# A change to a kernel

A Trainium2 kernel in raw Bass. Each change is traced through the code before it is run; then its result is given, and at the end why.

## The inputs

From the reference program:

~~~python
kernel_name = 'mk_conv_seq_d1_conv_nchw16_5d5294'
~~~

The reference program's inputs, by name, type and shape:

~~~text
x: float32 [16, 16, 197, 768]
L0_conv_down_w: float32 [192, 768]
L0_conv_down_b: float32 [192]
L0_conv_ldw_w: float32 [192, 1, 3, 3]
L0_conv_lpw_w: float32 [192, 192]
L0_conv_lnorm_g: float32 [192]
L0_conv_lnorm_b: float32 [192]
L0_conv_tdw_w: float32 [192, 1, 3]
L0_conv_tpw_w: float32 [192, 192]
L0_conv_tmlp_w1: float32 [384, 192]
L0_conv_tmlp_b1: float32 [384]
L0_conv_tmlp_w2: float32 [192, 384]
L0_conv_tmlp_b2: float32 [192]
L0_conv_tnorm_g: float32 [192]
L0_conv_tnorm_b: float32 [192]
L0_conv_attn_in_w: float32 [576, 192]
L0_conv_attn_in_b: float32 [576]
L0_conv_attn_out_w: float32 [192, 192]
L0_conv_attn_out_b: float32 [192]
L0_conv_aproj_w: float32 [192, 192]
L0_conv_aproj_b: float32 [192]
L0_conv_anorm_g: float32 [192]
L0_conv_anorm_b: float32 [192]
L0_conv_gate_w1: float32 [192, 384]
L0_conv_gate_b1: float32 [192]
L0_conv_gate_w2: float32 [576, 192]
L0_conv_gate_b2: float32 [576]
L0_conv_up_w: float32 [768, 192]
L0_conv_up_b: float32 [768]
L0_conv_cls_w: float32 [768, 192]
L0_conv_cls_b: float32 [768]
~~~

## The kernel

This version passes the check below. Parts that the changes do not touch are left out, as marked.

~~~python
from contextlib import ExitStack
import concourse.bass as bass
from concourse import mybir
F32 = mybir.dt.float32
U32 = mybir.dt.uint32
ACT = mybir.ActivationFunctionType
ALU = mybir.AluOpType
AX = mybir.AxisListType
B, T, SIDE, C, A = 16, 16, 14, 768, 192
HW = SIDE * SIDE
PT = 2 * HW
HA = A // 2
KC = C // 128
PAIRS = T // 2
NPAIR = B * PAIRS
HID = 2 * A
KH = HID // 128
TOPK, HEADS = 8, 4
DH = A // HEADS
NANC = T * TOPK
EPS = 1e-5
PITCH = SIDE + 1
FP = PITCH * PITCH
GUARD = PITCH + 1
ROWS = 2 * SIDE + 1
SPAN = ROWS * PITCH
# ... lines 27 to 40 left out
NSETUP = 2 * A + 2 * HID
CHAIN = {
# ... lines 43 to 49 left out
def after(engine, clip, step):
    steps = CHAIN[engine]
    return clip * len(steps) + (steps.index(step) + 1)
def build(nc, xp, xcls, wdown, w96, wsetup, wcls, w2, aout, v96, v48, v128, consts, out, outcls):
    ds = bass.ds
    with ExitStack() as ctx:
        def sb(name, shape, dt=F32):
            return ctx.enter_context(nc.sbuf_tensor(name, shape, dt))
        def sem(name):
            return ctx.enter_context(nc.semaphore(name))
        WD = sb("WD", [128, KC, A])
        W = sb("W", [HA, NW96])
        W1P = sb("W1P", [HA, 2, HID])
        W2 = sb("W2", [128, KH, A])
        AOUT = sb("AOUT", [DH, HEADS, A])
        VA = sb("VA", [HA, NV96])
        VH = sb("VH", [DH, 3, HEADS])
        VP = sb("VP", [128, KH + 2 * KC])
        CST = sb("CST", [128, 2, 128])
        ONES = sb("ONES", [HA, 128])
        EPSC = sb("EPSC", [HA, 1])
        WARM = sb("WARM", [HA, 1])
        WM = sb("WM", [128, 8])
# ... lines 73 to 78 left out
        LPW, UP, AIN = wt("lpw", A), wt("up", C), wt("attn_in", 3 * A)
        APR, GW1, GW2 = wt("aproj", A), wt("gate1", A), wt("gate2", 3 * A)
        LDW = vec("ldw").rearrange("p (h k) -> p h k", k=9)
        TDW = vec("tdw").rearrange("p (h k) -> p h k", k=3)
        IDENT, MASK = CST[:, 0, :], CST[:, 1, :]
        XA = sb("XA", [128, KC, PT])
        XC = sb("XC", [128, KC, PT])
        PH = sb("PH", [HA, 2, GUARD + 4 * FP + 2])
        DL = sb("DL", [HA, 2, T + 2, HW])
        NRM = sb("NRM", [HA, 4, PAIRS, PT])
        CV = sb("CV", [HA, 2, 2 * FP])
        TV = sb("TV", [HA, 2, PT])
        GL = sb("GL", [HA, 2, PT])
        H1 = sb("H1", [128, KH, PT])
        AD = sb("AD", [HA, 2, PT])
        PD = sb("PD", [HA, 2, 2, PT])
        ADS = sb("ADS", [HA, PT])
        SQ = sb("SQ", [HA, 2, PT])
        SQS = sb("SQS", [HA, 2, PT])
        RY = sb("RY", [HA, 2, PT])
        RT = sb("RT", [HA, 2, PT])
        FT = sb("FT", [HA, 2, PT])
        FU = sb("FU", [HA, 2, 2, PT])
        FS = sb("FS", [HA, 2, B * T])
        MX = sb("MX", [1, 2, TOPK])
        IDN = sb("IDN", [1, 2 * TOPK], U32)
        IDX = sb("IDX", [1, 2 * PAIRS, 2 * TOPK], U32)
        DPS = sb("DPS", [HA, 2, 2, PAIRS])
        G = sb("G", [HA, 2, 2, NANC])
        TOK = sb("TOK", [HA, 2, NANC])
        QH = sb("QH", [DH, HEADS, NANC])
        KHD = sb("KHD", [DH, HEADS, NANC])
        VV = sb("VV", [NANC, A])
        S = sb("S", [NANC, HEADS, NANC])
        ST = sb("ST", [NANC, HEADS, NANC])
        SM = sb("SM", [NANC, 3, HEADS])
        OH = sb("OH", [DH, HEADS, NANC])
        A1 = sb("A1", [HA, 2, NANC])
        A2 = sb("A2", [HA, 2, NANC])
        XCN = sb("XCN", [HA, 2, NANC])
        ASQ = sb("ASQ", [HA, 2, NANC])
        AY = sb("AY", [HA, NANC])
        AT = sb("AT", [HA, NANC])
        Z = sb("Z", [HA, 2, NANC])
        GIN = sb("GIN", [HA, 4])
        GH = sb("GH", [HA, 2])
        GT = sb("GT", [HA, 6])
        GM = sb("GM", [HA, 2])
        GG = sb("GG", [HA, 6])
        GB = sb("GB", [HA, 6])
        GC = sb("GC", [HA, 2])
        PS = ctx.enter_context(nc.psum_tensor("PS", [128, 8, 512], F32))
# ... lines 131 to 141 left out
        delta_ready = sem("delta_ready")
# ... lines 143 to 153 left out
        local_out = sem("local_out")
# ... lines 155 to 158 left out
        w2_done = sem("w2_done")
        trans_out = sem("trans_out")
# ... lines 161 to 170 left out
        scattered = sem("scattered")
# ... lines 172 to 176 left out
        chain_dve = sem("chain_dve")
# ... lines 178 to 183 left out
        WEIGHT_LOADS = 10
# ... lines 185 to 187 left out
        HK = KC // 2
        def halves(bank, n=PT, p=HA):
# ... lines 190 to 202 left out
        def _(sp):
# ... lines 204 to 221 left out
            AHEAD = PAIRS + 2
# ... lines 223 to 244 left out
        def _(pe):
            setup = XC[0:HA].rearrange("p k n -> p (k n)")
            TPW = setup[:, 0:2 * A].rearrange("p (h c) -> p h c", h=2)
# ... lines 248 to 264 left out
            def down_start(s):
                pe.wait_ge(h_ready, KH * s)
            def down_blocks(s, blocks):
                for k in blocks:
                    if k % HK == 0:
                        pe.wait_ge(xa_loaded[k // HK], 16 * s + 16)
                    for m in range(2):
                        mm = nc.tensor.matmul(PS[0:HA, m, 0:PT], WD[:, k, HA * m:HA * m + HA], XA[:, k, :],
                                              start=(k == 0), stop=(k == KC - 1))
                    if k % HK == HK - 1:
                        mm.then_inc(xa_used, 1)
            def down(s):
                down_start(s)
                down_blocks(s, range(KC))
            def local(s):
                pe.wait_ge(conv_gelu, 2 * s + 2)
                pe.wait_ge(trans_out, 2 * s + 1)
                for m in range(2):
                    for h in range(2):
                        mm = nc.tensor.matmul(PS[0:HA, 2 + m, 0:PT], LPW[:, h, HA * m:HA * m + HA], GL[:, h, :],
                                              start=(h == 0), stop=(h == 1))
                mm.then_inc(lpw_done, 1)
            def salience(s):
                pe.wait_ge(abs_summed, s + 1)
                pe.wait_ge(newton_a, s)
                nc.tensor.matmul(PS[0:1, 7, 0:PT], ONES[:, 0:1], ADS[:], start=True, stop=True).then_inc(sal_ready, 1)
            def hidden(s, blocks=range(KH), with_a=True):
                if blocks[0] == 0:
                    pe.wait_ge(tconv_gelu, s + 1)
                    if with_a:
                        pe.wait_ge(ph_ready, 2 * s + 4)
                    pe.wait_ge(newton_a, s + 1)
                for m in blocks:
                    for h in range(2):
                        mm = nc.tensor.matmul(PS[:, (0, 1, 6)[m], 0:PT], W1P[:, h, 128 * m:128 * m + 128], TV[:, h, :],
                                              start=(h == 0), stop=(h == 1))
                    mm.then_inc(w1_done, 1)
            def transition(s):
                pe.wait_ge(local_out, s + 1)
                for k in range(KH):
                    pe.wait_ge(h_ready, KH * s + (KH + k + 1))
                    for m in range(2):
                        mm = nc.tensor.matmul(PS[0:HA, 2 + m, 0:PT], W2[:, k, HA * m:HA * m + HA], H1[:, k, :],
                                              start=(k == 0), stop=(k == KH - 1))
                mm.then_inc(w2_done, 1)
            def stats(s, with_a=True):
                for n in range(2):
                    pe.wait_ge(sq_summed, 2 * s + (n + 2))
                    if n and with_a:
                        pe.wait_ge(topk_step, 5 * s + 10)
                    mm = nc.tensor.matmul(PS[0:HA, 6 + n, 0:PT], ONES[:, 0:HA], SQS[:, n, :], start=True, stop=True)
                mm.then_inc(stats_done, 1)
            def up_block(k, m):
                pe.wait_ge(resid, KC * k + (m + 1))
                for h in range(2):
                    mm = nc.tensor.matmul(PS[:, 4 + m % 2, 0:PT], UP[:, h, 128 * m:128 * m + 128],
                                          FU[:, k & 1, h, :], start=(h == 0), stop=(h == 1))
                mm.then_inc(up_done, 1)
            def up(k):
                pe.wait_ge(scattered, k + 2)
                for m in range(KC):
                    up_block(k, m)
            def up_after_chain(k, c):
                pe.wait_ge(scattered, k + 2)
                for m, step in ((0, "gate2"), (1, "newton1")):
                    pe.wait_ge(chain_dve, after("dve", c, step))
                    up_block(k, m)
                for m in range(2, KC):
                    up_block(k, m)
            def heads(c):
                if not isinstance(c, int) or c:
                    pe.wait_ge(resid, KC * PAIRS * c - (KC - 2))
                pe.wait_ge(chain_dve, after("dve", c, "tok"))
                for part in range(2):
                    for hd in range(HEADS):
                        col = part * A + hd * DH
                        for h in range(2):
                            mm = nc.tensor.matmul(PS[0:DH, 4 + part, hd * NANC:(hd + 1) * NANC], AIN[:, h, col:col + DH],
                                                  TOK[:, h, :], start=(h == 0), stop=(h == 1))
                mm.then_inc(chain_pe, 1)
            def values(c):
                pe.wait_ge(chain_dve, after("dve", c, "q"))
                for h in range(2):
                    mm = nc.tensor.matmul(PS[:, 4, 0:A], TOK[:, h, :], AIN[:, h, 2 * A:3 * A], start=(h == 0), stop=(h == 1))
                mm.then_inc(chain_pe, 1)
            def scores(c):
                pe.wait_ge(chain_dve, after("dve", c, "k"))
                for hd in range(HEADS):
                    mm = nc.tensor.matmul(PS[:, 5, hd * NANC:(hd + 1) * NANC], QH[:, hd, :], KHD[:, hd, :], start=True, stop=True)
                mm.then_inc(chain_pe, 1)
            def turn(c):
                pe.wait_ge(chain_act, after("act", c, "v"))
                pe.wait_ge(chain_dve, after("dve", c, "prob"))
                for hd in range(HEADS):
                    mm = nc.tensor.transpose(PS[:, 4, hd * NANC:(hd + 1) * NANC], S[:, hd, :], IDENT)
                mm.then_inc(chain_pe, 1)
            def mix(c):
                pe.wait_ge(chain_dve, after("dve", c, "turned"))
                for hd in range(HEADS):
                    mm = nc.tensor.matmul(PS[0:DH, 5, hd * NANC:(hd + 1) * NANC], VV[:, hd * DH:(hd + 1) * DH], ST[:, hd, :],
                                          start=True, stop=True)
                mm.then_inc(chain_pe, 1)
            def attn_out(c):
                pe.wait_ge(chain_dve, after("dve", c, "mixed"))
                for m in range(2):
                    for hd in range(HEADS):
                        mm = nc.tensor.matmul(PS[0:HA, 4, m * NANC:(m + 1) * NANC], AOUT[:, hd, HA * m:HA * m + HA],
                                              OH[:, hd, :], start=(hd == 0), stop=(hd == HEADS - 1))
                mm.then_inc(chain_pe, 1)
            def anchors(c):
                pe.wait_ge(chain_dve, after("dve", c, "out"))
                for m in range(2):
                    for h in range(2):
                        mm = nc.tensor.matmul(PS[0:HA, 5, m * NANC:(m + 1) * NANC], APR[:, h, HA * m:HA * m + HA],
                                              A1[:, h, :], start=(h == 0), stop=(h == 1))
                mm.then_inc(chain_pe, 1)
            def mean_gate1(c):
                pe.wait_ge(chain_dve, after("dve", c, "ap_scaled"))
                for h in range(2):
                    nc.tensor.matmul(PS[0:HA, 4, 0:NANC], ONES[:, 0:HA], A2[:, h, :], start=(h == 0), stop=(h == 1))
                for m in range(2):
                    for q in range(4):
                        mm = nc.tensor.matmul(PS[0:HA, 4, 256 + m:257 + m], GW1[:, q, HA * m:HA * m + HA],
                                              GIN[:, q:q + 1], start=(q == 0), stop=(q == 3))
                mm.then_inc(chain_pe, 1)
            def anchor_var(c):
                pe.wait_ge(chain_act, after("act", c, "square"))
                for h in range(2):
                    mm = nc.tensor.matmul(PS[0:HA, 5, 0:NANC], ONES[:, 0:HA], ASQ[:, h, :], start=(h == 0), stop=(h == 1))
                mm.then_inc(chain_pe, 1)
            def gate2(c):
                pe.wait_ge(chain_act, after("act", c, "gelu"))
                for q in range(6):
                    for h in range(2):
                        mm = nc.tensor.matmul(PS[0:HA, 4, 300 + q:301 + q], GW2[:, h, HA * q:HA * q + HA], GH[:, h:h + 1],
                                              start=(h == 0), stop=(h == 1))
                mm.then_inc(chain_pe, 1)
            def upper_half(s):
                local(s - 1)
                hidden(s - 1, (0,))
                salience(s)
                hidden(s - 1, (1, 2))
                transition(s - 1)
            def first_pair(b):
                s, c = b * PAIRS, b - 1
                down_start(s)
                down_blocks(s, (0, 1, 2))
                heads(c)
                down_blocks(s, (3,))
                values(c)
                scores(c)
                down_blocks(s, (4, 5))
                turn(c)
                stats(s - 2)
                mix(c)
                local(s - 1)
                attn_out(c)
                hidden(s - 1, (0,))
                anchors(c)
                salience(s)
                hidden(s - 1, (1, 2))
                mean_gate1(c)
                transition(s - 1)
                anchor_var(c)
                gate2(c)
            def other_pairs(b):
                with pe.Fori(1, PAIRS) as j:
                    s = b * PAIRS + j
                    k = s - (PAIRS + 1)
                    down_start(s)
                    down_blocks(s, (0, 1))
                    pe.wait_ge(scattered, k + 2)
                    for m in range(4):
                        up_block(k, m)
                        if m == 1:
                            stats(s - 2)
                        if m < 3:
                            down_blocks(s, (m + 2,))
                    down_blocks(s, (5,))
                    up_block(k, 4)
                    up_block(k, 5)
                    upper_half(s)
            down(0)
            salience(0)
# ... lines 449 to 451 left out
                down(j)
                stats(j - 2)
                upper_half(j)
            first_pair(1)
            with pe.Fori(2, B) as b:
                other_pairs(b - 1)
                first_pair(b)
                up_after_chain((b - 1) * PAIRS - 1, b - 1)
            other_pairs(B - 1)
            s, c = NPAIR, B - 1
            heads(c)
            values(c)
            scores(c)
            stats(s - 2, False)
            turn(c)
            local(s - 1)
            mix(c)
            hidden(s - 1, (0, 1, 2), False)
            attn_out(c)
            transition(s - 1)
            anchors(c)
            mean_gate1(c)
            stats(s - 1, False)
            anchor_var(c)
            gate2(c)
            up_after_chain(s - PAIRS - 1, c)
            with pe.Fori(NPAIR - PAIRS, NPAIR) as k:
                up(k)
            pe.wait_ge(cls_loaded, 32)
            pe.wait_ge(cls_mean, 1)
            WC = XC[0:HA].rearrange("p k n -> p (k n)")[:, 0:2 * C].rearrange("p (h n) -> p h n", h=2)
            for m in range(KC):
                pe.wait_ge(resid, KC * NPAIR + 2)
                if m >= 2:
                    pe.wait_ge(cls_out, m - 1)
# ... lines 487 to 491 left out
        def _(act):
# ... lines 493 to 498 left out
            def take_ph(s, j):
                act.wait_ge(xa_used, 2 * s + 4)
                hold(act, delta_ready, 2 * s)
                for h in range(2):
                    nc.scalar.activation(window(PH, h, ph_base(j & 1)),
                                         PS[0:HA, h, 0:PT].rearrange("p (f r c) -> p f r c", f=2, c=SIDE),
                                         ACT.Identity, bias=vec("down_b")[:, h:h + 1]).then_inc(ph_ready, 1)
            def take_abs(s, b, j):
                act.wait_ge(delta_ready, 2 * s + 2)
                hold(act, abs_summed, s)
                for h in range(2):
                    nc.scalar.activation(AD[:, h, :], DL[:, h, ds(2 * j + 1, 2), :].rearrange("p f n -> p (f n)"), ACT.Abs,
                                         accum_out=DPS[:, h, b & 1, ds(j, 1)]).then_inc(abs_ready, 1)
            def take_local(s, j):
                act.wait_ge(lpw_done, s + 1)
                hold(act, fused, s + 1)
                nc.scalar.activation(NRM[:, 0:2, j, :], halves(2), ACT.Identity).then_inc(local_out, 1)
                act.wait_ge(local_out, s + 1)
                hold(act, sq_summed, 2 * s + 1)
                nc.scalar.activation(SQ[:], NRM[:, 0:2, j, :], ACT.Square).then_inc(sq_ready, 1)
            def tconv_gelu_of(s):
                act.wait_ge(tconv_taps, 6 * s + 6)
                nc.scalar.activation(TV[:], TV[:], ACT.Gelu).then_inc(tconv_gelu, 1)
            def hidden_gelus(s):
                act.wait_ge(w2_done, s + 1)
                for m in range(KH):
                    act.wait_ge(w1_done, KH * s + (m + 2))
                    nc.scalar.activation(H1[:, m, :], PS[:, (0, 1, 6)[m], 0:PT], ACT.Gelu,
                                         bias=VP[:, m:m + 1]).then_inc(h_ready, 1)
            def take_transition(s, j):
                hold(act, w2_done, s + 2)
                for h in range(2):
                    nc.scalar.activation(NRM[:, 2 + h, j, :], PS[0:HA, 2 + h, 0:PT], ACT.Identity,
                                         bias=vec("mlp_b2")[:, h:h + 1]).then_inc(trans_out, 1)
                act.wait_ge(trans_out, 2 * s + 3)
                hold(act, sq_summed, 2 * s + 2)
                nc.scalar.activation(SQ[:], NRM[:, 2:4, j, :], ACT.Square).then_inc(sq_ready, 1)
            def conv_gelus(s):
                act.wait_ge(conv_taps, 18 * s + 18)
                act.wait_ge(lpw_done, s)
                for h in range(2):
                    nc.scalar.activation(GL[:, h, :].rearrange("p (f r c) -> p f r c", f=2, c=SIDE),
                                         window(CV, h, 0), ACT.Gelu).then_inc(conv_gelu, 1)
            def gelu_table():
                nc.scalar.activation(WARM[:], EPSC[:], ACT.Gelu)
            def rsqrts(s):
                act.wait_ge(stats_done, s + 2)
                act.wait_ge(normed, s + 1)
                act.wait_ge(normed_trans, s + 1)
                nc.scalar.activation(RY[:], halves(6), ACT.Abs_reciprocal_sqrt, bias=EPSC[:]).then_inc(rs_first, 1)
                act.wait_ge(rs_first, s + 1)
                nc.scalar.activation(RT[:], RY[:], ACT.Square).then_inc(rs_square, 1)
# ... lines 551 to 555 left out
            def take_values(c):
                act.wait_ge(chain_pe, after("pe", c, "v"))
                nc.scalar.activation(VV[:], PS[:, 4, 0:A], ACT.Identity).then_inc(chain_act, 1)
            def attn_exp(c):
                act.wait_ge(chain_dve, after("dve", c, "shifted"))
                nc.scalar.activation(S[:], S[:], ACT.Exp).then_inc(chain_act, 1)
            def anchor_squares(c):
                act.wait_ge(chain_dve, after("dve", c, "centred"))
                nc.scalar.activation(ASQ[:], XCN[:], ACT.Square).then_inc(chain_act, 1)
            def gate_gelu(c):
                act.wait_ge(chain_dve, after("dve", c, "gate1"))
                nc.scalar.activation(GH[:], GH[:], ACT.Gelu).then_inc(chain_act, 1)
            def gate_exp(c):
                act.wait_ge(chain_dve, after("dve", c, "gshift"))
                nc.scalar.activation(GT[:], GT[:], ACT.Exp).then_inc(chain_act, 1)
            def anchor_rsqrt(c):
                act.wait_ge(chain_pe, after("pe", c, "var"))
                nc.scalar.activation(AY[:], PS[0:HA, 5, 0:NANC], ACT.Abs_reciprocal_sqrt, bias=EPSC[:]).then_inc(chain_act, 1)
                act.wait_ge(chain_act, after("act", c, "rsqrt"))
                nc.scalar.activation(AT[:], AY[:], ACT.Square).then_inc(chain_act, 1)
            def first_pair(b):
                s, c = b * PAIRS, b - 1
                take_values(c)
                attn_exp(c)
                take_ph(s, 0)
                rsqrts(s - 2)
                conv_gelus(s - 1)
                take_abs(s, b, 0)
                tconv_gelu_of(s - 1)
                take_local(s - 1, PAIRS - 1)
                hidden_gelus(s - 1)
                anchor_squares(c)
                gate_gelu(c)
                take_transition(s - 1, PAIRS - 1)
                gate_exp(c)
                anchor_rsqrt(c)
                act.wait_ge(chain_dve, after("dve", c, "const2"))
                weigh(s - PAIRS, 0)
            def pair(s, b, j):
                take_ph(s, j)
                conv_gelus(s - 1)
                take_abs(s, b, j)
                tconv_gelu_of(s - 1)
                take_local(s - 1, j - 1)
                hidden_gelus(s - 1)
                take_transition(s - 1, j - 1)
            def other_pairs(b):
                with act.Fori(1, PAIRS) as j:
                    s = b * PAIRS + j
                    weigh(s - PAIRS, j)
                    rsqrts(s - 2)
                    gelu_table()
                    pair(s, b, j)
# ... lines 609 to 625 left out
            take_local(s - 1, PAIRS - 1)
            hidden_gelus(s - 1)
            take_transition(s - 1, PAIRS - 1)
            anchor_squares(c)
            gate_gelu(c)
            rsqrts(s - 1)
            gate_exp(c)
            anchor_rsqrt(c)
            act.wait_ge(chain_dve, after("dve", c, "const2"))
            with act.Fori(0, PAIRS) as j:
                weigh(NPAIR - PAIRS + j, j)
        @block.gpsimd
        def _(pool):
# ... lines 639 to 644 left out
            def sum_abs(s):
                pool.wait_ge(abs_ready, 2 * s + 2)
                pool.wait_ge(sal_ready, s)
                nc.gpsimd.tensor_tensor(ADS[:], AD[:, 0, :], AD[:, 1, :], ALU.add).then_inc(abs_summed, 1)
            def sum_squares(s, n):
                pool.wait_ge(sq_ready, 2 * s + (n + 1))
                pool.wait_ge(stats_done, s + 1)
                nc.gpsimd.tensor_tensor(SQS[:, n, :], SQ[:, 0, :], SQ[:, 1, :], ALU.add).then_inc(sq_summed, 1)
            def tokens(k):
                for f in range(2):
# ... lines 655 to 675 left out
            def first_pair(b):
                s = b * PAIRS
                sum_abs(s)
                sum_squares(s - 1, 0)
                norm_transition(s - 2, PAIRS - 2)
                gather(s, b, 0)
                sum_squares(s - 1, 1)
                scatter(s - PAIRS, 0)
            def other_pairs(b):
                with pool.Fori(1, PAIRS) as j:
                    s = b * PAIRS + j
                    scatter(s - PAIRS, j)
                    sum_abs(s)
                    sum_squares(s - 1, 0)
                    norm_transition(s - 2, (j + (PAIRS - 2)) & (PAIRS - 1))
                    gather(s, b, j)
                    sum_squares(s - 1, 1)
# ... lines 693 to 716 left out
        def _(dve):
# ... lines 718 to 740 left out
            def delta(s, b, j):
                dve.wait_ge(ph_ready, 2 * s + 2)
                here = ph_base(j & 1)
                before = here if isinstance(j, int) and j == 0 else ph_base(1 - (j & 1)) + FP
                for f, prev in ((0, before), (1, here)):
                    v.tensor_tensor(DL[:, :, ds(2 * j + 1 + f, 1), :].rearrange("p h f (r c) -> p h (f r) c", c=SIDE),
                                    frame2(PH, here + f * FP), frame2(PH, prev), ALU.subtract).then_inc(delta_ready, 1)
            def anchor_source(s, j):
                dve.wait_ge(gathered, s)
                for f in range(2):
                    dve.wait_ge(delta_ready, 2 * s + (f + 1))
                    v.tensor_tensor(PD[:, s & 1, :, f * HW:(f + 1) * HW].rearrange("p h (r c) -> p h r c", c=SIDE),
                                    frame2(PH, ph_base(j & 1) + f * FP),
                                    DL[:, :, ds(2 * j + 1 + f, 1), :].rearrange("p h f (r c) -> p h (f r) c", c=SIDE),
                                    ALU.add).then_inc(ph_delta, 1)
            def tconv(s, j, taps, with_a=True):
                for k in taps:
                    if k == 0:
                        dve.wait_ge(w1_done, KH * s + 1)
                        dve.wait_ge(delta_ready, 2 * s + 2)
                    if k == 2 and with_a:
                        dve.wait_ge(delta_ready, 2 * s + 4)
                    for h in range(2):
                        src = DL[:, h, ds(2 * j + k, 2), :].rearrange("p f n -> p (f n)")
                        if k == 0:
# ... lines 766 to 770 left out
                        tap.then_inc(tconv_taps, 1)
            def conv_taps_of(s, j, first, last):
                for step in range(first, last):
                    k, h = step // 2, step % 2
                    src = rows(PH, h, ph_base(j & 1) + (k // 3 - 1) * PITCH + (k % 3 - 1))
                    dst = rows(CV, h, 0)
                    if k == 0:
                        if h == 0:
                            dve.wait_ge(conv_gelu, 2 * s)
                        tap = v.tensor_scalar(dst, src, LDW[:, h, 0:1], None, ALU.mult)
                    else:
                        dve.wait_ge(conv_taps, 18 * s + (step - 1))
                        tap = v.scalar_tensor_tensor(out=dst, in0=src, scalar=LDW[:, h, k:k + 1], in1=dst,
                                                     op0=ALU.mult, op1=ALU.add)
                    tap.then_inc(conv_taps, 1)
            def frame_sums(k):
                dve.wait_ge(scattered, k + 2)
                v.tensor_reduce(FS[:, :, ds(2 * k, 2)], FU[:, k & 1, :, :].rearrange("p h (f n) -> p h f n", f=2), AX.X, ALU.add).then_inc(frames_summed, 1)
            def residual(k, m):
                dve.wait_ge(up_done, KC * k + (m + 1 + 2 * KC))
                if m % HK == 0:
                    dve.wait_ge(xc_loaded[m // HK], 16 * k + 16)
                v.scalar_tensor_tensor(out=XC[:, m, :], in0=PS[:, 4 + m % 2, 0:PT], scalar=VP[:, KH + m:KH + m + 1],
                                       in1=XC[:, m, :], op0=ALU.add, op1=ALU.add).then_inc(resid, 1)
            def topk(s):
                hold(dve, sal_ready, s + 1)
                for f in range(2):
                    sal = PS[0:1, 7, f * HW:(f + 1) * HW]
                    v.max(MX[:, f, :], sal).then_inc(topk_step, 1)
                for f in range(2):
                    sal = PS[0:1, 7, f * HW:(f + 1) * HW]
                    hold(dve, topk_step, 5 * s + 2)
                    v.max_index(IDN[:, f * TOPK:(f + 1) * TOPK], MX[:, f, :], sal).then_inc(topk_step, 1)
                dve.wait_ge(topk_step, 5 * s + 4)
                v.tensor_copy(IDX[0:1, s & (2 * PAIRS - 1), :], IDN[:]).then_inc(topk_step, 1)
            def fuse(k, j):
                dve.wait_ge(up_done, KC * k + KC)
                dve.wait_ge(frames_summed, k + 1)
                for h in range(2):
                    dve.wait_ge(weighted, 2 * k + (h + 1))
                    last = v.scalar_tensor_tensor(out=FU[:, k & 1, h, :], in0=NRM[:, h, j, :], scalar=GG[:, h:h + 1],
                                                  in1=FT[:, h, :], op0=ALU.mult, op1=ALU.add)
                last.then_inc(fused, 1)
            def newton_start(s):
                dve.wait_ge(rs_square, s + 1)
                v.scalar_tensor_tensor(out=RT[:], in0=halves(6), scalar=EPSC[:], in1=RT[:],
                                       op0=ALU.add, op1=ALU.mult).then_inc(newton_a, 1)
            def newton_end(s, j):
                dve.wait_ge(newton_a, s + 2)
                v.tensor_scalar(RT[:], RT[:], -0.5, 1.5, ALU.mult, ALU.add).then_inc(newton_b, 1)
                dve.wait_ge(newton_b, s + 1)
                v.tensor_tensor(RY[:], RY[:], RT[:], ALU.mult).then_inc(newton_c, 1)
                dve.wait_ge(newton_c, s + 1)
                at = NRM[:, 0:2, j, :]
                v.tensor_tensor(at, at, RY[:, 0:1, :].to_broadcast([HA, 2, PT]), ALU.mult).then_inc(normed, 1)
            def link(instruction, c, step):
                instruction.then_inc(chain_dve, 1)
                dve.wait_ge(chain_dve, after("dve", c, step))
            def clip_delta(c):
                link(v.tensor_reduce(GIN[:, 0:2], DPS[:, :, c & 1, :], AX.X, ALU.add), c, "dp")
                link(v.tensor_scalar(GIN[:, 0:2], GIN[:, 0:2], 1.0 / (T * HW), None, ALU.mult), c, "dp_scaled")
                dve.wait_ge(gathered, PAIRS * c + (PAIRS + 1))
                link(v.tensor_copy(TOK[:], G[:, c & 1, :, :]), c, "tok")
            def take_heads(c):
                dve.wait_ge(chain_pe, after("pe", c, "qk"))
                for part, dst, step in ((0, QH, "q"), (1, KHD, "k")):
                    link(v.tensor_tensor(dst[:], PS[0:DH, 4 + part, 0:HEADS * NANC].rearrange("p (h n) -> p h n", h=HEADS),
                                         VH[:, part, :].unsqueeze(2).to_broadcast([DH, HEADS, NANC]), ALU.add), c, step)
            def softmax_top(c):
                dve.wait_ge(chain_pe, after("pe", c, "scores"))
                link(v.scalar_tensor_tensor(out=S[:], in0=PS[:, 5, 0:HEADS * NANC].rearrange("p (h n) -> p h n", h=HEADS),
                                            scalar=float(DH) ** -0.5,
                                            in1=MASK.unsqueeze(1).to_broadcast([NANC, HEADS, NANC]),
                                            op0=ALU.mult, op1=ALU.add), c, "masked")
                link(v.tensor_reduce(SM[:, 0, :], S[:], AX.X, ALU.max), c, "max")
                link(v.tensor_tensor(S[:], S[:], SM[:, 0, :].unsqueeze(2).to_broadcast([NANC, HEADS, NANC]),
                                     ALU.subtract), c, "shifted")
            def softmax_end(c):
                dve.wait_ge(chain_act, after("act", c, "exp"))
                link(v.tensor_reduce(SM[:, 1, :], S[:], AX.X, ALU.add), c, "sum")
                link(v.reciprocal(SM[:, 2, :], SM[:, 1, :]), c, "recip")
                link(v.tensor_tensor(S[:], S[:], SM[:, 2, :].unsqueeze(2).to_broadcast([NANC, HEADS, NANC]),
                                     ALU.mult), c, "prob")
            def take_turned(c):
                dve.wait_ge(chain_pe, after("pe", c, "turned"))
                link(v.tensor_copy(ST[:], PS[:, 4, 0:HEADS * NANC].rearrange("p (h n) -> p h n", h=HEADS)), c, "turned")
            def take_mixed(c):
                dve.wait_ge(chain_pe, after("pe", c, "mixed"))
                link(v.tensor_tensor(OH[:], PS[0:DH, 5, 0:HEADS * NANC].rearrange("p (h n) -> p h n", h=HEADS),
                                     VH[:, 2, :].unsqueeze(2).to_broadcast([DH, HEADS, NANC]), ALU.add), c, "mixed")
            def take_projected(c, bank, dst, bias, step):
                dve.wait_ge(chain_pe, after("pe", c, step))
                link(v.tensor_tensor(dst[:], PS[0:HA, bank, 0:2 * NANC].rearrange("p (h n) -> p h n", h=2),
                                     vec(bias).unsqueeze(2).to_broadcast([HA, 2, NANC]), ALU.add), c, step)
            def take_anchors(c):
                take_projected(c, 5, A2, "proj_b", "anchor")
                link(v.tensor_reduce(GIN[:, 2:4], A2[:], AX.X, ALU.add), c, "ap")
                link(v.tensor_scalar(GIN[:, 2:4], GIN[:, 2:4], 1.0 / NANC, None, ALU.mult), c, "ap_scaled")
            def centre(c):
                dve.wait_ge(chain_pe, after("pe", c, "mean_gate1"))
                link(v.tensor_tensor(XCN[:], A2[:], PS[0:HA, 4, 0:NANC].unsqueeze(1).to_broadcast([HA, 2, NANC]),
                                     ALU.subtract), c, "centred")
                link(v.tensor_tensor(GH[:], vec("gate_b1"), PS[0:HA, 4, 256:258], ALU.add), c, "gate1")
            three = [HA, 3, 2]
            g3 = GT[:].rearrange("p (g h) -> p g h", h=2)
            def gates_top(c):
                dve.wait_ge(chain_pe, after("pe", c, "gate2"))
                link(v.tensor_tensor(GT[:], vec("gate_b2"), PS[0:HA, 4, 300:306], ALU.add), c, "gate2")
                link(v.tensor_tensor(GM[:], GT[:, 0:2], GT[:, 2:4], ALU.max), c, "gmax1")
                link(v.tensor_tensor(GM[:], GM[:], GT[:, 4:6], ALU.max), c, "gmax2")
                link(v.tensor_tensor(g3, g3, GM[:].unsqueeze(1).to_broadcast(three), ALU.subtract), c, "gshift")
            def gates_end(c):
                dve.wait_ge(chain_act, after("act", c, "gate_exp"))
                link(v.tensor_tensor(GM[:], GT[:, 0:2], GT[:, 2:4], ALU.add), c, "gsum1")
                link(v.tensor_tensor(GM[:], GM[:], GT[:, 4:6], ALU.add), c, "gsum2")
                link(v.reciprocal(GM[:], GM[:]), c, "grecip")
                link(v.tensor_tensor(g3, g3, GM[:].unsqueeze(1).to_broadcast(three), ALU.mult), c, "gates")
                link(v.tensor_tensor(GG[:], GT[:], vec("gain"), ALU.mult), c, "gains")
                link(v.tensor_tensor(GB[:], GT[:], vec("beta"), ALU.mult), c, "betas")
                link(v.tensor_tensor(GC[:], GB[:, 0:2], GB[:, 2:4], ALU.add), c, "const1")
                link(v.tensor_tensor(GC[:], GC[:], GB[:, 4:6], ALU.add), c, "const2")
            def anchor_norm(c):
                dve.wait_ge(chain_act, after("act", c, "rsqrt_sq"))
                link(v.scalar_tensor_tensor(out=AT[:], in0=PS[0:HA, 5, 0:NANC], scalar=EPSC[:], in1=AT[:],
                                            op0=ALU.add, op1=ALU.mult), c, "newton1")
                link(v.tensor_scalar(AT[:], AT[:], -0.5, 1.5, ALU.mult, ALU.add), c, "newton2")
                link(v.tensor_tensor(AY[:], AY[:], AT[:], ALU.mult), c, "newton3")
                dve.wait_ge(scattered, PAIRS * c + 1)
                link(v.tensor_tensor(Z[:], XCN[:], AY[:].unsqueeze(1).to_broadcast([HA, 2, NANC]), ALU.mult), c, "znorm")
                link(v.tensor_tensor(Z[:], Z[:], GG[:, 4:6].unsqueeze(2).to_broadcast([HA, 2, NANC]), ALU.mult), c, "z")
            def first_pair(b, with_up):
                s, c = b * PAIRS, b - 1
                conv_taps_of(s - 1, 1, 0, 7)
                clip_delta(c)
                take_heads(c)
                conv_taps_of(s - 1, 1, 7, 9)
                softmax_top(c)
                conv_taps_of(s - 1, 1, 9, 11)
                softmax_end(c)
                conv_taps_of(s - 1, 1, 11, 13)
                take_turned(c)
                conv_taps_of(s - 1, 1, 13, 16)
                take_mixed(c)
                conv_taps_of(s - 1, 1, 16, 18)
                take_projected(c, 4, A1, "out_b", "out")
                tconv(s - 1, PAIRS - 1, (0, 1))
                newton_start(s - 2)
                delta(s, b, 0)
                tconv(s - 1, PAIRS - 1, (2,))
                take_anchors(c)
                anchor_source(s, 0)
                centre(c)
                newton_end(s - 2, PAIRS - 2)
                gates_top(c)
                topk(s)
                gates_end(c)
                anchor_norm(c)
                fuse(s - PAIRS, 0)
                if with_up:
                    for m in range(KC):
                        residual(s - PAIRS - 1, m)
                    frame_sums(s - PAIRS - 1)
            def other_pairs(b):
                with dve.Fori(1, PAIRS) as j:
                    s = b * PAIRS + j
                    k = s - (PAIRS + 1)
                    conv_taps_of(s - 1, j - 1, 0, 10)
                    for m in range(4):
                        if m == 1:
                            fuse(s - PAIRS, j)
                        residual(k, m)
                        conv_taps_of(s - 1, j - 1, 2 * m + 10, 2 * m + 12)
                    newton_start(s - 2)
                    tconv(s - 1, j - 1, (0, 1))
                    delta(s, b, j)
                    tconv(s - 1, j - 1, (2,))
                    residual(k, 4)
                    residual(k, 5)
                    anchor_source(s, j)
                    frame_sums(k)
                    newton_end(s - 2, (j + (PAIRS - 2)) & (PAIRS - 1))
                    topk(s)
# ... lines 953 to 976 left out
            clip_delta(c)
            take_heads(c)
            softmax_top(c)
            softmax_end(c)
            newton_start(s - 2)
            take_turned(c)
            conv_taps_of(s - 1, 1, 0, 18)
            tconv(s - 1, PAIRS - 1, (0, 1, 2), False)
            take_mixed(c)
            newton_end(s - 2, PAIRS - 2)
            take_projected(c, 4, A1, "out_b", "out")
            take_anchors(c)
            centre(c)
            newton_start(s - 1)
            newton_end(s - 1, PAIRS - 1)
            gates_top(c)
            gates_end(c)
            anchor_norm(c)
            fuse(NPAIR - PAIRS, 0)
            for m in range(KC):
                residual(NPAIR - PAIRS - 1, m)
            frame_sums(NPAIR - PAIRS - 1)
            with dve.Fori(1, PAIRS) as j:
                k = NPAIR - PAIRS + j
                fuse(k, j)
# ... lines 1002 to 1006 left out
            frame_sums(NPAIR - 1)
            dve.wait_ge(frames_summed, NPAIR + 2)
            v.tensor_scalar(FS[:], FS[:], 1.0 / HW, None, ALU.mult).then_inc(cls_mean, 1)
            XK = XA[:].rearrange("p k n -> p (k n)")[:, 0:KC * B * T].rearrange("p (k n) -> p k n", k=KC)
            dve.wait_ge(cls_loaded, 32)
            for m in range(KC):
                dve.wait_ge(cls_mm, m + 1)
                v.scalar_tensor_tensor(out=XK[:, m, :], in0=PS[:, 4 + m % 2, 0:B * T],
                                       scalar=VP[:, KH + KC + m:KH + KC + m + 1], in1=XK[:, m, :],
                                       op0=ALU.add, op1=ALU.add).then_inc(cls_out, 1)
def kernel(**inputs):
    import numpy as np
# ... lines 1019 to 1052 left out
    args = [nc.dram_tensor(k, v.shape, F32, kind="ExternalInput").ap() for k, v in arrays.items()]
    args.append(nc.dram_tensor("out", (NPAIR, 128, KC, PT), F32, kind="ExternalOutput").ap())
    args.append(nc.dram_tensor("outcls", (128, KC * B * T), F32, kind="ExternalOutput").ap())
# ... lines 1056 to 1061 left out
~~~

## The check

Each version is built for the chip and then run in the instruction-level simulator with its race detector on. The run must end, and the outputs must be finite and agree with the reference within bounds. A version can fail by a data race, a semaphore race, a deadlock, NaN or inf, wrong values, a read of memory that it has not written, or a refusal by the build. The simulator fills memory that was never written with NaN and refuses most reads of bytes that still belong to an earlier tile. The race detector takes semaphore waits and drains, with what follows from them, as order. Queue order serves between TensorE's matmuls and transposes, except in the row-tile case below; on another engine it does not order a compute instruction's write after an earlier compute instruction's read, whatever the distance. It also counts as data races, when nothing orders them, two engines on one PSUM bank and 32-partition quadrant, reads included; two matmuls from different row tiles of one tiling mode into one bank and quadrant; and two Pool instructions in which different Q7 cores both read or both write the same 16 partitions, the cores being counted from each operand's start partition. A wait on an engine's compute instruction covers its earlier compute instructions. Most reads of SBUF or PSUM bytes last written under another tensor's name are refused, padding included.

## Change 1, to the kernel above

~~~diff
--- before.py
+++ after.py
@@ -299,14 +299,16 @@
                         mm = nc.tensor.matmul(PS[:, (0, 1, 6)[m], 0:PT], W1P[:, h, 128 * m:128 * m + 128], TV[:, h, :],
                                               start=(h == 0), stop=(h == 1))
                     mm.then_inc(w1_done, 1)
-            def transition(s):
-                pe.wait_ge(local_out, s + 1)
-                for k in range(KH):
+            def transition(s, blocks=range(KH)):
+                if blocks[0] == 0:
+                    pe.wait_ge(local_out, s + 1)
+                for k in blocks:
                     pe.wait_ge(h_ready, KH * s + (KH + k + 1))
                     for m in range(2):
                         mm = nc.tensor.matmul(PS[0:HA, 2 + m, 0:PT], W2[:, k, HA * m:HA * m + HA], H1[:, k, :],
                                               start=(k == 0), stop=(k == KH - 1))
-                mm.then_inc(w2_done, 1)
+                if blocks[-1] == KH - 1:
+                    mm.then_inc(w2_done, 1)
             def stats(s, with_a=True):
                 for n in range(2):
                     pe.wait_ge(sq_summed, 2 * s + (n + 2))
@@ -314,23 +316,20 @@
                         pe.wait_ge(topk_step, 5 * s + 10)
                     mm = nc.tensor.matmul(PS[0:HA, 6 + n, 0:PT], ONES[:, 0:HA], SQS[:, n, :], start=True, stop=True)
                 mm.then_inc(stats_done, 1)
-            def up_block(k, m):
+            def up_block(k, m, bank=4):
                 pe.wait_ge(resid, KC * k + (m + 1))
                 for h in range(2):
-                    mm = nc.tensor.matmul(PS[:, 4 + m % 2, 0:PT], UP[:, h, 128 * m:128 * m + 128],
+                    mm = nc.tensor.matmul(PS[:, bank + m % 2, 0:PT], UP[:, h, 128 * m:128 * m + 128],
                                           FU[:, k & 1, h, :], start=(h == 0), stop=(h == 1))
                 mm.then_inc(up_done, 1)
             def up(k):
                 pe.wait_ge(scattered, k + 2)
                 for m in range(KC):
                     up_block(k, m)
-            def up_after_chain(k, c):
-                pe.wait_ge(scattered, k + 2)
-                for m, step in ((0, "gate2"), (1, "newton1")):
-                    pe.wait_ge(chain_dve, after("dve", c, step))
-                    up_block(k, m)
-                for m in range(2, KC):
-                    up_block(k, m)
+            def up_in_chain(k, m):
+                if m == 0:
+                    pe.wait_ge(trans_out, 2 * k + (2 * PAIRS + 3))
+                up_block(k, m, 2)
             def heads(c):
                 if not isinstance(c, int) or c:
                     pe.wait_ge(resid, KC * PAIRS * c - (KC - 2))
@@ -405,28 +404,39 @@
                 salience(s)
                 hidden(s - 1, (1, 2))
                 transition(s - 1)
-            def first_pair(b):
+            def chain_end(c, with_up=True):
+                k = c * PAIRS - 1
+                ups = (lambda blocks: [up_in_chain(k, m) for m in blocks]) if with_up else (lambda blocks: None)
+                attn_out(c)
+                if with_up:
+                    pe.wait_ge(scattered, k + 2)
+                ups((0,))
+                anchors(c)
+                ups((1,))
+                mean_gate1(c)
+                ups((2,))
+                anchor_var(c)
+                gate2(c)
+                ups((3, 4, 5))
+            def first_pair(b, with_up=True):
                 s, c = b * PAIRS, b - 1
                 down_start(s)
-                down_blocks(s, (0, 1, 2))
+                down_blocks(s, (0, 1, 2, 3))
                 heads(c)
-                down_blocks(s, (3,))
+                stats(s - 2)
+                down_blocks(s, (4,))
                 values(c)
                 scores(c)
-                down_blocks(s, (4, 5))
-                turn(c)
-                stats(s - 2)
-                mix(c)
+                down_blocks(s, (5,))
                 local(s - 1)
-                attn_out(c)
                 hidden(s - 1, (0,))
-                anchors(c)
                 salience(s)
                 hidden(s - 1, (1, 2))
-                mean_gate1(c)
-                transition(s - 1)
-                anchor_var(c)
-                gate2(c)
+                turn(c)
+                transition(s - 1, (0,))
+                mix(c)
+                transition(s - 1, (1, 2))
+                chain_end(c, with_up)
             def other_pairs(b):
                 with pe.Fori(1, PAIRS) as j:
                     s = b * PAIRS + j
@@ -434,15 +444,15 @@
                     down_start(s)
                     down_blocks(s, (0, 1))
                     pe.wait_ge(scattered, k + 2)
-                    for m in range(4):
+                    up_block(k, 0)
+                    down_blocks(s, (2,))
+                    up_block(k, 1)
+                    stats(s - 2)
+                    down_blocks(s, (3,))
+                    up_block(k, 2)
+                    down_blocks(s, (4, 5))
+                    for m in (3, 4, 5):
                         up_block(k, m)
-                        if m == 1:
-                            stats(s - 2)
-                        if m < 3:
-                            down_blocks(s, (m + 2,))
-                    down_blocks(s, (5,))
-                    up_block(k, 4)
-                    up_block(k, 5)
                     upper_half(s)
             down(0)
             salience(0)
@@ -452,29 +462,23 @@
                 down(j)
                 stats(j - 2)
                 upper_half(j)
-            first_pair(1)
+            first_pair(1, False)
             with pe.Fori(2, B) as b:
                 other_pairs(b - 1)
                 first_pair(b)
-                up_after_chain((b - 1) * PAIRS - 1, b - 1)
             other_pairs(B - 1)
             s, c = NPAIR, B - 1
             heads(c)
             values(c)
             scores(c)
             stats(s - 2, False)
+            local(s - 1)
             turn(c)
-            local(s - 1)
+            hidden(s - 1, (0, 1, 2), False)
             mix(c)
-            hidden(s - 1, (0, 1, 2), False)
-            attn_out(c)
             transition(s - 1)
-            anchors(c)
-            mean_gate1(c)
             stats(s - 1, False)
-            anchor_var(c)
-            gate2(c)
-            up_after_chain(s - PAIRS - 1, c)
+            chain_end(c)
             with pe.Fori(NPAIR - PAIRS, NPAIR) as k:
                 up(k)
             pe.wait_ge(cls_loaded, 32)
@@ -575,13 +579,14 @@
                 nc.scalar.activation(AT[:], AY[:], ACT.Square).then_inc(chain_act, 1)
             def first_pair(b):
                 s, c = b * PAIRS, b - 1
+                rsqrts(s - 2)
                 take_values(c)
-                attn_exp(c)
+                gelu_table()
                 take_ph(s, 0)
-                rsqrts(s - 2)
                 conv_gelus(s - 1)
                 take_abs(s, b, 0)
                 tconv_gelu_of(s - 1)
+                attn_exp(c)
                 take_local(s - 1, PAIRS - 1)
                 hidden_gelus(s - 1)
                 anchor_squares(c)
@@ -594,8 +599,8 @@
             def pair(s, b, j):
                 take_ph(s, j)
                 conv_gelus(s - 1)
+                tconv_gelu_of(s - 1)
                 take_abs(s, b, j)
-                tconv_gelu_of(s - 1)
                 take_local(s - 1, j - 1)
                 hidden_gelus(s - 1)
                 take_transition(s - 1, j - 1)
@@ -626,9 +631,9 @@
             take_local(s - 1, PAIRS - 1)
             hidden_gelus(s - 1)
             take_transition(s - 1, PAIRS - 1)
+            rsqrts(s - 1)
             anchor_squares(c)
             gate_gelu(c)
-            rsqrts(s - 1)
             gate_exp(c)
             anchor_rsqrt(c)
             act.wait_ge(chain_dve, after("dve", c, "const2"))
@@ -759,7 +764,7 @@
                         dve.wait_ge(w1_done, KH * s + 1)
                         dve.wait_ge(delta_ready, 2 * s + 2)
                     if k == 2 and with_a:
-                        dve.wait_ge(delta_ready, 2 * s + 4)
+                        dve.wait_ge(delta_ready, 2 * s + 3)
                     for h in range(2):
                         src = DL[:, h, ds(2 * j + k, 2), :].rearrange("p f n -> p (f n)")
                         if k == 0:
@@ -786,11 +791,11 @@
             def frame_sums(k):
                 dve.wait_ge(scattered, k + 2)
                 v.tensor_reduce(FS[:, :, ds(2 * k, 2)], FU[:, k & 1, :, :].rearrange("p h (f n) -> p h f n", f=2), AX.X, ALU.add).then_inc(frames_summed, 1)
-            def residual(k, m):
+            def residual(k, m, bank=4):
                 dve.wait_ge(up_done, KC * k + (m + 1 + 2 * KC))
                 if m % HK == 0:
                     dve.wait_ge(xc_loaded[m // HK], 16 * k + 16)
-                v.scalar_tensor_tensor(out=XC[:, m, :], in0=PS[:, 4 + m % 2, 0:PT], scalar=VP[:, KH + m:KH + m + 1],
+                v.scalar_tensor_tensor(out=XC[:, m, :], in0=PS[:, bank + m % 2, 0:PT], scalar=VP[:, KH + m:KH + m + 1],
                                        in1=XC[:, m, :], op0=ALU.add, op1=ALU.add).then_inc(resid, 1)
             def topk(s):
                 hold(dve, sal_ready, s + 1)
@@ -898,51 +903,60 @@
                 dve.wait_ge(scattered, PAIRS * c + 1)
                 link(v.tensor_tensor(Z[:], XCN[:], AY[:].unsqueeze(1).to_broadcast([HA, 2, NANC]), ALU.mult), c, "znorm")
                 link(v.tensor_tensor(Z[:], Z[:], GG[:, 4:6].unsqueeze(2).to_broadcast([HA, 2, NANC]), ALU.mult), c, "z")
+            def chain_end(c, with_up=True):
+                def add(*blocks):
+                    for m in blocks:
+                        if with_up:
+                            residual(c * PAIRS - 1, m, 2)
+                take_projected(c, 4, A1, "out_b", "out")
+                add(0)
+                take_anchors(c)
+                add(1)
+                centre(c)
+                add(2)
+                gates_top(c)
+                add(3)
+                gates_end(c)
+                anchor_norm(c)
+                fuse(c * PAIRS, 0)
+                add(4, 5)
+                if with_up:
+                    frame_sums(c * PAIRS - 1)
             def first_pair(b, with_up):
                 s, c = b * PAIRS, b - 1
-                conv_taps_of(s - 1, 1, 0, 7)
+                conv_taps_of(s - 1, 1, 0, 11)
                 clip_delta(c)
+                conv_taps_of(s - 1, 1, 11, 13)
                 take_heads(c)
-                conv_taps_of(s - 1, 1, 7, 9)
+                conv_taps_of(s - 1, 1, 13, 18)
                 softmax_top(c)
-                conv_taps_of(s - 1, 1, 9, 11)
-                softmax_end(c)
-                conv_taps_of(s - 1, 1, 11, 13)
-                take_turned(c)
-                conv_taps_of(s - 1, 1, 13, 16)
-                take_mixed(c)
-                conv_taps_of(s - 1, 1, 16, 18)
-                take_projected(c, 4, A1, "out_b", "out")
+                newton_start(s - 2)
                 tconv(s - 1, PAIRS - 1, (0, 1))
-                newton_start(s - 2)
                 delta(s, b, 0)
                 tconv(s - 1, PAIRS - 1, (2,))
-                take_anchors(c)
                 anchor_source(s, 0)
-                centre(c)
                 newton_end(s - 2, PAIRS - 2)
-                gates_top(c)
+                softmax_end(c)
                 topk(s)
-                gates_end(c)
-                anchor_norm(c)
-                fuse(s - PAIRS, 0)
-                if with_up:
-                    for m in range(KC):
-                        residual(s - PAIRS - 1, m)
-                    frame_sums(s - PAIRS - 1)
+                take_turned(c)
+                take_mixed(c)
+                chain_end(c, with_up)
             def other_pairs(b):
                 with dve.Fori(1, PAIRS) as j:
                     s = b * PAIRS + j
                     k = s - (PAIRS + 1)
                     conv_taps_of(s - 1, j - 1, 0, 10)
-                    for m in range(4):
-                        if m == 1:
-                            fuse(s - PAIRS, j)
-                        residual(k, m)
-                        conv_taps_of(s - 1, j - 1, 2 * m + 10, 2 * m + 12)
+                    residual(k, 0)
+                    conv_taps_of(s - 1, j - 1, 10, 12)
+                    fuse(s - PAIRS, j)
+                    residual(k, 1)
+                    conv_taps_of(s - 1, j - 1, 12, 15)
+                    residual(k, 2)
+                    conv_taps_of(s - 1, j - 1, 15, 18)
                     newton_start(s - 2)
                     tconv(s - 1, j - 1, (0, 1))
                     delta(s, b, j)
+                    residual(k, 3)
                     tconv(s - 1, j - 1, (2,))
                     residual(k, 4)
                     residual(k, 5)
@@ -982,20 +996,11 @@
             take_turned(c)
             conv_taps_of(s - 1, 1, 0, 18)
             tconv(s - 1, PAIRS - 1, (0, 1, 2), False)
+            newton_end(s - 2, PAIRS - 2)
             take_mixed(c)
-            newton_end(s - 2, PAIRS - 2)
-            take_projected(c, 4, A1, "out_b", "out")
-            take_anchors(c)
-            centre(c)
             newton_start(s - 1)
             newton_end(s - 1, PAIRS - 1)
-            gates_top(c)
-            gates_end(c)
-            anchor_norm(c)
-            fuse(NPAIR - PAIRS, 0)
-            for m in range(KC):
-                residual(NPAIR - PAIRS - 1, m)
-            frame_sums(NPAIR - PAIRS - 1)
+            chain_end(c)
             with dve.Fori(1, PAIRS) as j:
                 k = NPAIR - PAIRS + j
                 fuse(k, j)
~~~

### Trace

1. The hunks, in order.
- PE `transition`: takes `blocks`; the `local_out` wait only with block 0, the `w2_done` increment only with block 2; banks 2, 3.
- PE `up_block`: `bank` argument. `up_after_chain` is removed; new `up_in_chain` writes banks 2, 3 and waits on `trans_out` at m = 0.
- PE `chain_end` and `first_pair`: new order; `stats` earlier, `turn` and `mix` later, up blocks placed inside the chain.
- PE `other_pairs`: `down_blocks(s, (4, 5))` now precedes up blocks 3 to 5.
- PE tail: `first_pair(1, False)`; the last clip ends in `chain_end(c)`.
- ACT `first_pair`: `rsqrts` first, `gelu_table()` added (WARM), `attn_exp` later.
- ACT `pair`: `tconv_gelu_of` before `take_abs`.
- ACT tail: `rsqrts(s - 1)` earlier.
- DVE `tconv`: the `delta_ready` wait drops from `2 * s + 4` to `2 * s + 3` (DL).
- DVE `residual`: `bank` argument.
- DVE `chain_end`, `first_pair`, `other_pairs` and tail: new orders, chain residuals read banks 2, 3.

2. The preloads and the bodies of `hold`, `gather`, `scatter`, `weigh`, `norm_transition` and the SP loads are left out. Counts are taken from printed waits. `take_transition(s)` adds 2 to `trans_out` and then waits for `2 * s + 3`, so it raises the count to 2s+3. `newton_end` waits `newton_a >= s + 2`, so `newton_start(s - 2)` gives s. `transition` waits `KH * s + (KH + k + 1)`, so `hidden_gelus(s - 2)` ends at 3s. `up_block` waits `KC * k + (m + 1)`. `heads` waits 48c−4 after k = 8c−2, which is 6(8c−1) increments, so `resid` starts at 2 and an up block waits for the residual two back.

3. Is the lowered `tconv` wait enough? Tap 2 reads `DL[:, h, ds(2 * j + 2, 2), :]`, rows 2j+2 and 2j+3. For j = 0, s = 8 these are rows 2 and 3. Row 3 is written by f = 0 of `delta(9, ...)`, increment 2·9+1 = 19 = 2·8+3. For j = 7 the rows are 16 and 17; `delta(s, b, 0)` writes rows 1 and 2, which do not overlap them. `take_abs` keeps its own wait `2 * s + 2`. The wait covers the read.

4. `first_pair(1, False)`, s = 8, c = 0: does it run through?
- `stats(6)` writes banks 6, 7. `down_start(8)` waited `h_ready >= 24`, the end of `hidden_gelus(6)`, the reader of bank 6. Bank 7 is guarded by `topk_step >= 40`, the end of `topk(7)`.
- ACT `rsqrts(6)` then runs, `take_values(0)` follows PE `values`, and `take_ph(8, 0)` follows `down_blocks(s, (5,))`, which PE issues before `local(7)`.
- `local(7)` needs `conv_gelus(7)`, which needs 18 taps; DVE finishes them after `take_heads`, which needs only `heads`.
- `hidden(7, (0,))` needs `newton_a >= 8` and `tconv_gelu >= 8`. DVE gives `softmax_top`, `newton_start(6)`, `tconv`, `delta(8)` and tap 2 without any later PE step.
- `turn` waits for "v" and "prob"; `attn_exp` sits right after `tconv_gelu_of(7)`, and `softmax_end` follows it.
- With `ups` empty, PE reaches `mean_gate1`, DVE gives "centred", and ACT passes `anchor_squares`, `gate_gelu` and `take_transition(7)`.
No cycle appears in this trip.

5. Split accumulation: `transition(s - 1, (0,))` opens groups in banks 2 and 3 with `start=(k == 0)`, and `mix` writes bank 5 between the parts. The Trainium skill, page "PSUM — Partial Sum Buffer", states that a starting matmul clears written-bits only in the bank that holds its output. Banks 2 and 3 keep accumulating. `w2_done` still rises once per pair.

6. The added `gelu_table()` writes WARM as the previous one did. Between them ACT executes `act.wait_ge(trans_out, 2 * s + 3)` on a later instruction of its own, which covers the earlier write; the same wait precedes the next call. It reads EPSC in SBUF, already read by `rsqrts`.

7. `other_pairs(1)`, j = 1, s = 9, k = 0. PE up 2 needs `resid >= 3` (residual 0), up 3 needs 4, up 4 needs 5, up 5 needs 6 (residual 3). Residual 3 now follows `delta(9)`, which needs `take_ph(9)`, which needs the end of `down(9)`. PE issues `down_blocks(s, (4, 5))` before up 3, so that chain is satisfied. `tconv_gelu_of(8)` needs tap 2, after residual 3, which needs only up 3. For j = 4 (s = 12, k = 3) up 5 waits 24; for j = 7 (s = 15, k = 6) it waits 42, residual (6, 3). The pattern is the same, and `heads(1)` waits 44, residual (6, 5), which frees banks 4 and 5.

8. `first_pair(2)` with ups: s = 16, c = 1, k = 7. After `transition(15, (1, 2))`, `attn_out(1)` and `scattered >= 9`, PE executes `pe.wait_ge(trans_out, 2 * k + (2 * PAIRS + 3))`, that is 14 + 19 = 33. By step 2, `take_transition(14)` leaves 31, and only `take_transition(15)` reaches 33. That is the needed guard, because banks 2, 3 hold the transition result until ACT reads it. Can ACT get there?

9. The ACT hunk ends on the unchanged context `hidden_gelus(s - 1)`, `anchor_squares(c)`; after it the printed order remains `gate_gelu(c)`, `take_transition(s - 1, PAIRS - 1)`. So ACT must first pass `act.wait_ge(chain_dve, after("dve", c, "centred"))`. That increment comes from `centre(1)`, which begins with `dve.wait_ge(chain_pe, after("pe", c, "mean_gate1"))`. In PE `chain_end` the order is `attn_out`, `ups((0,))`, `anchors`, `ups((1,))`, `mean_gate1`. PE issues `mean_gate1(1)` only after the wait for 33. DVE stops earlier still: `add(0)` calls `residual(7, 0, 2)`, which waits `up_done >= 42 + 13 = 55`, the increment of the blocked up block. The cycle:
- PE waits for `trans_out >= 33`, from ACT `take_transition(15)`.
- ACT waits for "centred", from DVE.
- DVE waits for `up_done >= 55`, from PE.
`take_transition` holds the only printed increment of `trans_out`. Each wait blocks its own instruction stream, so no timing breaks the loop.

10. Remaining places. The removed `up_after_chain` took with it the waits on "gate2" and "newton1", which guarded banks 4, 5. The next up block into bank 4, (8, 0), waits `resid >= 49`, residual (7, 4), issued on DVE after `gates_top` and `anchor_norm`, so both reads are covered. `local(16)` rewrites banks 2, 3 after up (8, 1) waited 50, residual (7, 5). In the tail, k = 119 and the wait is 238 + 19 = 257 = 2·127+3; there ACT issues `take_transition(s - 1, ...)` before `anchor_squares`, so the tail has no such cycle. No tensor is added, so no space sum is needed; `residual` has one PSUM input, as before.

11. Weighing. Steps 3 to 7 found each new access before clip 2 ordered by a printed wait, subject to the unseen SP and Pool bodies. Step 9 gives a cycle among PE, ACT and DVE in `first_pair(2)` that holds on every schedule and rests on printed lines. The run should stop there, with PE waiting for `trans_out >= 33` while the count stands at 31: a deadlock.

Verdict before the run: it deadlocks (chance of passing: 2 in 100).

### Result

The version deadlocked.

~~~text
DeadlockException: Deadlock detected!
simulate(): machine quiescent with 6 timeline(s) still parked — deadlock:
  Core 0: ACT waits for DVE, DVE waits for PE, PE waits for ACT.
  The program has branches, so an instruction said to be still to come may never run.
  Core 0: ACT is stuck at I-1825 (Activation, kernel.py:568): chain_dve (Sem149) is 50 and must be >= 54. DVE I-7514 (TensorReduce, kernel.py:835) adds 1 on each pass of its loop, and DVE is stuck in that loop at I-9329; 71 more instructions would add to it.
  Core 0: DVE is stuck at I-9329 (FusedRegOps, just before kernel.py:798): up_done (Sem145) is 54 and must be >= 55. PE I-574 (Matmult, kernel.py:322) adds 1 on each pass of its loop, and PE is stuck in that loop at I-8734; 29 more instructions would add to it.
  Core 0: PE is stuck at I-8734 (FusedRegOps, just before kernel.py:322): trans_out (Sem132) is 31 and must be >= 33. ACT I-1708 (Activation, kernel.py:535) adds 1 on each pass of its loop, and ACT is stuck in that loop at I-1825; 7 more instructions would add to it.
  Core 0: PL is stuck at I-4810 (EventSemaphore, just before kernel.py:657): sq_ready (Sem127) is 31 and must be >= 32. ACT I-1682 (Activation, kernel.py:522) adds 1 on each pass of its loop, and ACT is stuck in that loop at I-1825; 7 more instructions would add to it.
  Core 0: SP is stuck at I-8697 (FusedRegOps, just before kernel.py:221): resid (Sem146) is 44 and must be >= 47. DVE I-7108 (TensorScalarPtr, kernel.py:798) adds 1 on each pass of its loop, and DVE is stuck in that loop at I-9329; 35 more instructions would add to it.
~~~

## Trying a fix

Step 9 has this cycle: ACT lacks "centred" (50 of 54), DVE `up_done` 55, PE `trans_out` 33. Moving `take_transition` first cuts it. The tail has the same slip: `local` now precedes `turn`, while DVE's `take_turned` still precedes `conv_taps_of`.

~~~diff
--- before.py
+++ after.py
@@ -590,7 +590,7 @@
                 take_local(s - 1, PAIRS - 1)
                 hidden_gelus(s - 1)
+                take_transition(s - 1, PAIRS - 1)
                 anchor_squares(c)
                 gate_gelu(c)
-                take_transition(s - 1, PAIRS - 1)
                 gate_exp(c)
                 anchor_rsqrt(c)
@@ -994,6 +994,6 @@
             softmax_end(c)
             newton_start(s - 2)
+            conv_taps_of(s - 1, 1, 0, 18)
             take_turned(c)
-            conv_taps_of(s - 1, 1, 0, 18)
             tconv(s - 1, PAIRS - 1, (0, 1, 2), False)
             newton_end(s - 2, PAIRS - 2)
~~~

ACT reaches `trans_out` 33 after the last `transition` block, before any wait on the chain's end. In the tail, DVE finishes the taps that `local` needs before it waits for `turn`, and `tconv` still precedes `hidden`. The order of `chain_act` and `chain_dve` increments stays. The left-out SP, Pool and ACT tail lines remain the risk, since the run never got there; the printed waits show no further cycle. Chance of passing: 86 in 100.

The patched version passed the check.

The run confirms both cycles gone; the patched version was not run on a chip. The patch cures the first: the `trans_out` guard on banks 2 and 3 stays and its supplier comes earlier. On ACT `anchor_squares` and `gate_gelu` now follow `take_transition`. The tail hunk rests on reading, as no run tested it alone. No other printed place needs mending.

## Why change 1 failed

The rule comes from the code: a `wait_ge` holds its engine's stream, so the increment that it needs must not stand behind it, directly or through another engine.

The kernel before the change also issues `anchor_squares` ahead of `take_transition` on ACT, but its up blocks used banks 4 and 5 after `gate2`. The only `trans_out` wait ahead of `mean_gate1` was the one in `local(15)`, which `take_transition(14)` supplies.

The same rule decides the tail, by reading. `local(127)` waits for `conv_gelu`, which waits for all 18 steps of `conv_taps_of`. DVE had these behind `take_turned`, and so behind PE's `turn`. Before the change PE issued `turn(c)` ahead of `local(s - 1)`, which kept that order safe.

A chip would hang too: the Trainium skill, "Debugging Trainium Hangs", names unsatisfiable semaphore waits as a cause of hangs.

The trace in hindsight. The forecast was right, and steps 8 and 9 decided it. Step 2 inferred preloads from printed waits because the lines are left out; the message confirms those of `trans_out` and `resid`, fits that of `up_done`, and does not print `newton_a` or `h_ready`. Step 11's reservation about the SP and Pool bodies is settled by the patched version, which runs to the end with them unchanged. Step 7's "needs only up 3" leaves out that residual 3 also waits for `xc_loaded[1]`, since `m % HK` is 0 there; the cycle does not turn on it. Step 10's "the tail has no such cycle" holds for `trans_out` (257), but the step never ran the tail's order of `local`, `turn`, `take_turned` and `conv_taps_of`. It missed the second cycle, which the failing run did not reach and the patched version does not have.

To carry over. When a change adds a wait or moves a step in one engine's stream, find the instruction that supplies the count and list every wait ahead of it on its own engine; none may depend on work issued after the wait that needs the count. Do this for each copy of the schedule, the tail included.
